# A change to a kernel

A Trainium2 kernel in raw Bass for eight cores. Each change is traced through the code before it is run; then its result is given, and at the end why.

## The inputs

From the reference program:

~~~python
kernel_name = 'mk_seq_preln_d2_jaxref_r8_445b5a'
~~~

The reference program's inputs, by name, type and shape, before any split over the cores:

~~~text
L0_attn_x: float32 [2, 2048, 128]
L0_attn_w_qkv: float32 [128, 384]
L0_attn_w_proj: float32 [128, 128]
L0_attn_b_proj: float32 [128]
L0_ffn_w_gate: float32 [352, 128]
L0_ffn_w_up: float32 [352, 128]
L0_ffn_w_down: float32 [128, 352]
L1_attn_la_wqs: float32 [16, 128, 64]
L1_attn_la_wks: float32 [16, 128, 64]
L1_attn_la_wvs: float32 [16, 128, 64]
L1_attn_la_pw: float32 [1024, 128]
L1_attn_la_pb: float32 [128]
L1_attn_la_g: float32 [128]
L1_attn_la_b: float32 [128]
L1_attn_lf_w1: float32 [128, 512]
L1_attn_lf_b1: float32 [512]
L1_attn_lf_w2: float32 [512, 128]
L1_attn_lf_b2: float32 [128]
L1_attn_lf_g: float32 [128]
L1_attn_lf_b: float32 [128]
L1_attn_sa_wqs: float32 [16, 128, 64]
L1_attn_sa_wks: float32 [16, 128, 64]
L1_attn_sa_wvs: float32 [16, 128, 64]
L1_attn_sa_pw: float32 [1024, 128]
L1_attn_sa_pb: float32 [128]
L1_attn_sa_g: float32 [128]
L1_attn_sa_b: float32 [128]
L1_attn_pf_w1: float32 [128, 512]
L1_attn_pf_b1: float32 [512]
L1_attn_pf_w2: float32 [512, 128]
L1_attn_pf_b2: float32 [128]
L1_attn_pf_g: float32 [128]
L1_attn_pf_b: float32 [128]
L1_ffn_Wqkv: float32 [6, 128, 3072]
L1_ffn_q_scale: float32 [6, 64]
L1_ffn_k_scale: float32 [6, 64]
L1_ffn_Wo: float32 [6, 1024, 128]
L1_ffn_ln_g: float32 [6, 128]
L1_ffn_ln_b: float32 [6, 128]
L1_ffn_W1: float32 [6, 128, 682]
L1_ffn_b1: float32 [6, 682]
L1_ffn_W2: float32 [6, 341, 128]
L1_ffn_b2: float32 [6, 128]
~~~

## The kernel

This version passes the check below. Parts that the changes do not touch are left out, as marked.

~~~python
from contextlib import ExitStack
import concourse.bass as bass
from concourse import mybir
from concourse.alu_op_type import AluOpType as ALU
import numpy as np
F32 = mybir.dt.float32
BF16 = mybir.dt.bfloat16
ACT = mybir.ActivationFunctionType
AX = mybir.AxisListType
P = 128
D = 128
BATCH, SEQ = 2, 2048
NCORES = 8
CPB = NCORES // BATCH
NT = SEQ // P
NTB = NT
CH = 4
NC = NT // CH
CW = CH * P
EPS = 1e-5
W32 = 32
NWIN = SEQ // W32
NTD = 6
# ... lines 24 to 33 left out
HPG = 4
NG0 = H0 // HPG
QC = 512
H, HD = 16, 64
INNER = H * HD
HP = H // 2
# ... lines 40 to 45 left out
NJ2 = len(JW2)
ONE_ROW = 96
def upto(i, per=1, extra=0):
    return max((i + 1) * per + extra, 0)
# ... lines 50 to 52 left out
def has(t, n):
    return 0 <= t < n
# ... lines 55 to 59 left out
    def sb(self, name, shape, dt=F32):
        return self.ctx.enter_context(self.nc.sbuf_tensor(self.tag + name, shape, dt))
    def ps(self, name, shape, dt=F32):
        return self.ctx.enter_context(self.nc.psum_tensor(self.tag + name, shape, dt))
    def sem(self, name):
        self.sems.append(self.nc.alloc_semaphore(name=self.tag + name))
        return self.sems[-1]
# ... lines 67 to 70 left out
def bcast(ap, n):
    return ap.unsqueeze(2).broadcast_to([ap.shape[0], ap.shape[1], n])
# ... lines 73 to 90 left out
        st, mv = k.sb("st", [P, nt, 6]), k.sb("mv", [P, nt, 2])
        sd, rs = k.sb("sd", [P, nt]), k.sb("rs", [P, nt])
        eps = k.sb("eps", [P, 1])
        momented, rooted = k.sem("momented"), k.sem("rooted")
# ... lines 95 to 128 left out
    W = W32
    with ExitStack() as ctx:
        k = Kit(nc, ctx, "C_a_")
        xs = k.sb("xs", [P, 2, P])
        qT = k.sb("qT", [P, HP, P])
        kT = k.sb("kT", [P, HP, P])
        v = k.sb("v", [P, 4, INNER])
        z, pr, pn = k.sb("z", [P, H * W]), k.sb("pr", [P, H * W]), k.sb("pn", [P, H * W])
        pT = k.sb("pT", [P, H, W])
        band = k.sb("band", [P, H, P])
        oT = k.sb("oT", [P, HP, P])
        mx, sm, rs = k.sb("mx", [P, H]), k.sb("sm", [P, H]), k.sb("rs", [P, H])
        pt = k.ps("pt", [P, 2, 512])
        pS = k.ps("pS", [P, 2, 512])
        pO = k.ps("pO", [P, 2, 512])
        pv = k.ps("pv", [P, 2, 512])
        x_T, x_s, t_ps, t_sb = k.sem("x_T"), k.sem("x_s"), k.sem("t_ps"), k.sem("t_sb")
        scored, shifted, exped, scaled, p_T = (k.sem(n) for n in ("scored", "shifted", "exped", "scaled", "p_T"))
        banded, v_ps, v_sb, zeroed = k.sem("banded"), k.sem("v_ps"), k.sem("v_sb"), k.sem("zeroed")
        o_ps, o_sb, y_ps, y_sb = k.sem("o_ps"), k.sem("o_sb"), k.sem("y_ps"), k.sem("y_sb")
# ... lines 149 to 161 left out
            def features(t, c):
                if c == 0:
                    pe.wait_ge(x_s, upto(t))
                pe.wait_ge(t_sb, upto(t, 4, c - 5))
                for i in range(4):
                    col = (c * 4 + i) * P
                    last = nc.tensor.matmul(pt[:, c % 2, i * P:(i + 1) * P], w["wqk"][:, col:col + P], xs[:, t % 2, :],
                                            start=True, stop=True)
                last.then_inc(t_ps, 1)
# ... lines 171 to 184 left out
            def attend(t):
                pe.wait_ge(banded, upto(t))
                pe.wait_ge(v_sb, upto(t, 2))
                pe.wait_ge(o_sb, upto(t - 1))
                for i in range(HP):
                    for r in range(2):
                        col = (2 * i + r) * HD
                        last = nc.tensor.matmul(pO[64 * r:64 * r + 64, i // 4, (i % 4) * P:(i % 4 + 1) * P],
                                                v[:, t % 4, col:col + HD], band[:, r * HP + i, :], start=True, stop=True)
                last.then_inc(o_ps, 1)
# ... lines 195 to 198 left out
                    nc.tensor.matmul(pv[:, c, :], xs[:, t % 2, :], w["wv"][:, c * 512:(c + 1) * 512],
                                     start=True, stop=True).then_inc(v_ps, 1)
            def project(t):
                pe.wait_ge(o_sb, upto(t))
                pe.wait_ge(y_sb, upto(t - 1))
                pe.wait_ge(shifted, upto(min(t + 1, NT - 1)))
                for i in range(HP):
                    last = nc.tensor.matmul(y_bank, oT[:, i, :], w["wo"][:, i, :], start=(i == 0), stop=(i == HP - 1))
                last.then_inc(y_ps, 1)
# ... lines 208 to 299 left out
def moments(nc, dve, st, mv, src, n=CH):
# ... lines 301 to 304 left out
        last = nc.vector.bn_aggr(mv[:, i, :], st[:, i, :])
    return last
def normalise(nc, dve, out, src, mv, sd, rs, n=CH):
# ... lines 308 to 310 left out
        last = nc.vector.tensor_scalar(out[:, i, :], src[:, i, :], mv[:, i, 0:1], rs[:, i:i + 1],
                                       ALU.subtract, ALU.mult)
    return last
def relu_pass(nc, tag, R, w, const, prefetch=(), n_chunks=NC, ch=CH, plain=None):
    AHEAD = min(3, n_chunks)
    NJ = F1 // P
    with ExitStack() as ctx:
        k = Kit(nc, ctx, tag)
        st = k.sb("st", [P, 2, ch, 6])
        mv = k.sb("mv", [P, 2, ch, 2])
        sd = k.sb("sd", [P, 2, ch])
        rs = k.sb("rs", [P, 2, ch])
        xn = k.sb("xn", [P, ch, D])
        x1 = k.sb("x1", [P, AHEAD + 1, ch, D])
        x1T = k.sb("x1T", [P, 2, ch * P])
        hT = k.sb("hT", [P, NJ, ch * P])
# ... lines 327 to 330 left out
        py = k.ps("py", [P, CW])
        momented, rooted, n_sb = k.sem("momented"), k.sem("rooted"), k.sem("n_sb")
        gained, x1_sb, x_ps, x_T = k.sem("gained"), k.sem("x1_sb"), k.sem("x_ps"), k.sem("x_T")
        h_ps, h_sb, y_ps = k.sem("h_ps"), k.sem("h_sb"), k.sem("y_ps")
# ... lines 335 to 451 left out
        st, mv = k.sb("st", [P, CH, 6]), k.sb("mv", [P, CH, 2])
        sd, rs = k.sb("sd", [P, CH]), k.sb("rs", [P, CH])
        xn = k.sb("xn", [P, CH, D])
# ... lines 455 to 462 left out
        momented, rooted, n_sb, n_ps, n_T = (k.sem(n) for n in ("momented", "rooted", "n_sb", "n_ps", "n_T"))
        qk_ps, high, middle, split = k.sem("qk_ps"), k.sem("high"), k.sem("middle"), k.sem("split")
        v_ps, v_sb, ones, eps_set = k.sem("v_ps"), k.sem("v_sb"), k.sem("ones"), k.sem("eps_set")
# ... lines 466 to 487 left out
            def normed_features(c):
                pe.wait_ge(n_sb, upto(c))
                pe.wait_ge(n_T, upto(c - 1))
                for i in range(CH):
                    last = nc.tensor.transpose(pa[:, i * P:(i + 1) * P], xn[:, i, :], const["ident"][:, :])
                last.then_inc(n_ps, 1)
# ... lines 494 to 617 left out
def full_attention_pass(nc, Vc, AO, scratch, stacks, const, fp4):
    qst, kst, vst = stacks["q"], stacks["k"], stacks["v"]
    KT, NQ, NQT, NKB = NTB, SEQ // QC, QC // P, SEQ // 512
    NGRP = NG0
    STEPS = NGRP * NQ
    NU = HPG * NQT * NKB
    K = len(PAIRS) * HD0 + NPART
    with ExitStack() as ctx:
# ... lines 626 to 628 left out
        mx, mr = k.sb("mx", [P, NQT, HPG]), k.sb("mr", [P, NQT, HPG])
        mpart = k.sb("mpart", [P, NQT, HPG, NPART], BF16)
        oS = k.sb("oS", [P, QC])
        rs = k.sb("rs", [P, NQT * HPG])
        pM = k.ps("pM", [P, 3, 512])
        pS = k.ps("pS", [P, 4, 512])
        pO = k.ps("pO", [P, 512])
# ... lines 636 to 638 left out
        s_ps, e_sb, pv_done = k.sem("s_ps"), k.sem("e_sb"), k.sem("pv_done")
        halved, signed = k.sem("halved"), k.sem("signed")
        o_sb, o_tp, o_out = k.sem("o_sb"), k.sem("o_tp"), k.sem("o_out")
# ... lines 642 to 645 left out
        LEAD, OUT_KT, ROW_LAG = 12, 1, 2
# ... lines 647 to 651 left out
        first, rows_due = [], {}
# ... lines 653 to 657 left out
        done = NU + LEAD
# ... lines 659 to 671 left out
        last = []
# ... lines 673 to 678 left out
        def bank(use):
            return pM[:, index[use] % 3, :]
# ... lines 681 to 837 left out
            def output(n):
                act.wait_ge(pv_done, (n + 1) * KT)
                act.wait_ge(o_tp, n)
                nc.scalar.copy(oS[:, :], pO[:, :]).then_inc(o_sb, 1)
# ... lines 842 to 863 left out
            def output(use):
                n = use[1]
                dve.wait_ge(o_tp, n + 1)
                dve.drain()
                o = bank(use).rearrange("p (a d) -> p a d", d=32)
                nc.vector.reciprocal(rs[:, :].unsqueeze(2), o[:, :, HD0:HD0 + 1])
                dve.drain()
                nc.vector.tensor_tensor(out=AO[:, n, :, :], in0=o[:, :, 0:HD0],
                                        in1=bcast(rs[:, :], HD0), op=ALU.mult).then_inc(o_out, 1)
# ... lines 873 to 883 left out
def head_output_pass(nc, AO, R, w, const):
    NQ, NQT = SEQ // QC, QC // P
# ... lines 886 to 889 left out
        pa, py = k.ps("pa", [P, 2, CW]), k.ps("py", [P, 2, CW])
        a_in, a_ps, a_T, y_ps, y_in = (k.sem(n) for n in ("a_in", "a_ps", "a_T", "y_ps", "y_in"))
# ... lines 892 to 894 left out
            def features(c):
                pe.wait_ge(a_in, upto(c))
                pe.wait_ge(a_T, upto(c - 2))
                for i in range(CH):
                    last = nc.tensor.transpose(pa[:, c % 2, i * P:(i + 1) * P], at[:, c % 2, i, :], const["ident"][:, :])
                last.then_inc(a_ps, 1)
# ... lines 901 to 953 left out
    bm, sc, rc, hs = (b[n][:, 0:nb] for n in ("bm", "sc", "rc", "hs"))
    nc.vector.tensor_reduce(bm, x, AX.X, ALU.max, apply_absolute_value=True)
# ... lines 956 to 966 left out
    for mid in (3.5, 2.5):
# ... lines 968 to 971 left out
    for mid in (1.25, 0.75, 0.25):
# ... lines 973 to 975 left out
def fp4_pass(nc, R, fp4, const, prefetch=()):
# ... lines 977 to 988 left out
        st, mv = k.sb("st", [P, CH, 6]), k.sb("mv", [P, CH, 2])
        sd, rs = k.sb("sd", [P, CH]), k.sb("rs", [P, CH])
        xn = k.sb("xn", [P, CH, D])
# ... lines 992 to 1000 left out
        py = k.ps("py", [P, CW])
# ... lines 1002 to 1006 left out
        momented, rooted = k.sem("momented"), k.sem("rooted")
# ... lines 1008 to 1011 left out
        t_ps, t_sb, y_ps, y_in = k.sem("t_ps"), k.sem("t_sb"), k.sem("y_ps"), k.sem("y_in")
# ... lines 1013 to 1212 left out
        self.w = {"wqk": k.sb("wqk", [P, 2 * INNER]), "wv": k.sb("wv", [P, INNER]), "wo": k.sb("wo", [P, HP, D]),
                  "own": k.sb("own", [P, 64]), "pb": k.sb("pb", [P, D])}
# ... lines 1215 to 1234 left out
def across_pass(nc, E, Q, w, const, prefetch):
    NS, G = NT // 2, 4
    W = NWIN
    with ExitStack() as ctx:
        k = Kit(nc, ctx, "C_b_")
        xs = k.sb("xs", [P, 2, 3, P])
        qT = k.sb("qT", [P, HP, P])
        kT = k.sb("kT", [P, 2, HP, P])
        v = k.sb("v", [P, 2, 2, INNER])
        z, pr, pn = k.sb("z", [P, H * W]), k.sb("pr", [P, H * W]), k.sb("pn", [P, H * W])
        pT = k.sb("pT", [P, H, 2, W32])
        band = k.sb("band", [P, 2, H, 64])
        oT = k.sb("oT", [P, HP, P])
        mx, sm, rs = k.sb("mx", [P, H]), k.sb("sm", [P, H]), k.sb("rs", [P, H])
        pj = k.ps("pj", [P, 2, 512])
        pt = k.ps("pt", [P, 2, 512])
        pS = k.ps("pS", [P, 2, 512])
        pO = k.ps("pO", [P, 2, 512])
        x_T, x_s, t_ps, t_sb = k.sem("x_T"), k.sem("x_s"), k.sem("t_ps"), k.sem("t_sb")
        scored, shifted, exped, scaled, p_T = (k.sem(n) for n in ("scored", "shifted", "exped", "scaled", "p_T"))
        banded, v_ps, v_sb, zeroed = k.sem("banded"), k.sem("v_ps"), k.sem("v_sb"), k.sem("zeroed")
        o_ps, o_sb, y_ps, y_sb = k.sem("o_ps"), k.sem("o_sb"), k.sem("y_ps"), k.sem("y_sb")
# ... lines 1257 to 1262 left out
        def heads(ap):
            return ap.rearrange("p (h w) -> p h w", w=W)
        S3 = pS[:, :, :].rearrange("p r (h w) -> p (r h) w", w=W)
        C_BANK, X_BANK, Y_BANK = [0, 1, 1, 0, 1, 0], 1, 0
        @block.tensor
        def _(pe):
# ... lines 1269 to 1284 left out
                    last = nc.tensor.matmul(pt[:, C_BANK[c], i * P:(i + 1) * P], w["wqk"][:, col:col + P],
                                            xs[:, s % 2, c // 2, :], start=True, stop=True)
                last.then_inc(t_ps, 1)
            def scores(s, r):
                if r == 0:
                    pe.wait_ge(t_sb, upto(s, NF))
                    pe.wait_ge(shifted, upto(s - 1))
                for i in range(HP):
                    for g in range(G):
                        last = nc.tensor.matmul(
                            pS[W32 * g:W32 * g + W32, r, i * W:(i + 1) * W], qT[64 * r:64 * r + 64, i, W32 * g:W32 * g + W32],
                            kT[64 * r:64 * r + 64, g // 2, i, W * (g % 2):W * (g % 2) + W], start=True, stop=True,
                            skip_group_check=True)
                if r == 1:
                    last.then_inc(scored, 1)
# ... lines 1300 to 1304 left out
            def attend(s):
# ... lines 1306 to 1316 left out
            def project(s):
                pe.wait_ge(o_sb, upto(s))
                if s + 2 < NS:
                    pe.wait_ge(t_sb, upto(s + 2, NF, -NF + 1))
                else:
                    pe.wait_ge(t_sb, upto(NS - 1, NF))
                    pe.wait_ge(y_sb, upto(s - 1))
                for i in range(HP):
                    last = nc.tensor.matmul(pt[:, Y_BANK, 0:D], oT[:, i, :], w["wo"][:, i, :],
                                            start=(i == 0), stop=(i == HP - 1))
                last.then_inc(y_ps, 1)
            x_transposes(0)
            for s in range(NS + 2):
                now, one, two = (has(s - i, NS) for i in range(3))
# ... lines 1331 to 1345 left out
        def _(act):
            def make_band(s, half):
# ... lines 1348 to 1351 left out
                for g in (2 * half, 2 * half + 1):
                    j = g % 2
                    for kb in range(2):
                        rows = 64 * j + W32 * kb
# ... lines 1356 to 1438 left out
class RotaryWeights:
# ... lines 1440 to 1455 left out
    def output(self, l):
        return [(self.wo[:, :, :], self.a["L1_ffn_Wo"][l].rearrange("(c p) n -> p c n", p=P))]
    def feed(self, l):
# ... lines 1459 to 1465 left out
        for j, m in enumerate(JW2):
            for o, t in ((0, self.b1a), (F2, self.b1g)):
                moves.append((t[0:m, j:j + 1], b1[o + P * j:o + P * j + m].unsqueeze(1)))
# ... lines 1469 to 1479 stand in the diff
    last_of = [max(u for u, (l, _) in enumerate(items) if l == layer) for layer in range(DEPTH)]
    first_of = [min(u for u, (l, _) in enumerate(items) if l == layer) for layer in range(DEPTH)]
    here = [sets[l % 2] for l, _ in items]
    tile = [t for _, t in items]
# ... lines 1484 to 1491 stand in the diff
        z = k.sb("z", [P, H * W])
        pr = k.sb("pr", [P, H * W])
        pn = k.sb("pn", [P, H * W])
        pT = k.sb("pT", [P, H, 2, W32])
        band = k.sb("band", [P, H, P])
        edge = k.sb("edge", [P, H, W32])
# ... lines 1498 to 1509 stand in the diff
        pt = k.ps("pt", [P, 2, 512])
# ... lines 1511 to 1529 stand in the diff
            return len(turn) * (t + lag[use]) + place[use]
        def bank(use, t):
            return pt[:, slot(use, t) % 2, :]
        def bank_read(eng, use, t):
            s = slot(use, t) - 2
            while s >= -len(turn):
                before, back = turn[s % len(turn)]
                u = s // len(turn) - back
                if has(u, n_items):
                    if before[0] == "c":
                        eng.wait_ge(t_sb, upto(u, 4, int(before[1]) - 3))
# ... lines 1541 to 1544 left out
        def heads(ap):
            return ap.rearrange("p (h w) -> p h w", w=W)
        S3 = pS[:, :, :].rearrange("p r (h w) -> p (r h) w", w=W)
# ... lines 1548 to 1559 left out
        def _(sp):
            for l in range(1, DEPTH):
                for part, moves in enumerate(loads(l)):
# ... lines 1563 to 1569 stand in the diff
                        else:
                            sp.wait_ge(f_ps, upto(done))
                    for to, src in moves:
                        sp.dma_start(to, src).then_inc(w_in[part][l % 2], 16)
        @block.tensor
        def _(pe):
            def x_transpose(t):
                l, i = items[t]
                if l:
                    pe.wait_ge(f_sb, upto(items.index((l - 1, i))))
                bank_read(pe, "x", t)
                nc.tensor.transpose(bank("x", t)[:, 0:P], R[:, i, :], const["ident"][:, :]).then_inc(x_T, 1)
            def qk_chunk(t, c):
# ... lines 1583 to 1592 stand in the diff
                pe.wait_ge(normed, upto(t, 4, c - 3))
                for i in range(4):
                    last = nc.tensor.transpose(bank(f"c{c}", t)[:, i * P:(i + 1) * P], qn[:, c, i * P:(i + 1) * P],
                                               const["ident"][:, :])
                last.then_inc(t_ps, 1)
            def scores(t, r):
                if r == 0:
                    pe.wait_ge(t_sb, upto(t, 4))
                    pe.wait_ge(k_next, upto(t - 1))
# ... lines 1602 to 1610 stand in the diff
                        last = nc.tensor.matmul(
                            pS[lo:lo + W32, r, i * W:(i + 1) * W], qT[64 * r:64 * r + 64, i, lo:lo + W32],
                            kT[64 * r:64 * r + 64, t % 2, i, lo:lo + W], start=False, stop=True, skip_group_check=True)
                if r == 1:
                    last.then_inc(scored, 1)
            def attend(t):
                if t == 0:
                    pe.wait_ge(zeroed, 1)
                pe.wait_ge(banded, upto(t))
                pe.wait_ge(pool_banded, upto(t))
                pe.wait_ge(v_sb, upto(min(t + 2, n_items - 1), 2))
                for at in range(HP // 2):
                    four = [(r * HP + i, slice((2 * i + r) * HD, (2 * i + r + 1) * HD),
                             pO[64 * r:64 * r + 64, i // 4, at * P:(at + 1) * P]) for i in (at, at + HP // 2) for r in range(2)]
                    for h, cols, o in four:
                        nc.tensor.matmul(o, v[:, t % 4, cols], band[:, h, :], start=True, stop=False, skip_group_check=True)
                    for h, cols, o in four:
# ... lines 1628 to 1640 stand in the diff
                bank_read(pe, "out", t)
                for i in range(HP):
                    last = nc.tensor.matmul(bank("out", t)[:, 0:D], oT[:, i, :], here[t].wo[:, i, :],
                                            start=(i == 0), stop=(i == HP - 1))
                last.then_inc(y_ps, 1)
            def shift_rows(t):
                pe.wait_ge(y_sb, upto(t))
# ... lines 1648 to 1655 left out
            def normed_features(t):
                pe.wait_ge(n_sb, upto(t))
                bank_read(pe, "normed", t)
                nc.tensor.transpose(bank("normed", t)[:, 0:P], xn[:, :], const["ident"][:, :]).then_inc(n_ps, 1)
            def hidden(t):
# ... lines 1661 to 1663 left out
                for part, (o, done) in enumerate(((F2, gate_ps), (0, a_ps))):
# ... lines 1665 to 1667 left out
                    last.then_inc(done, 1)
            def down(t):
                pe.wait_ge(h_sb, upto(t, NJ2))
                bank_read(pe, "down", t)
                for j in range(NJ2):
                    m = P if j < NJ2 - 1 else ONE_ROW + 1
                    last = nc.tensor.matmul(bank("down", t)[:, 0:D], hT[0:m, j, :], here[t].w2[0:m, j, :],
# ... lines 1675 to 1722 stand in the diff
                if c == 0:
                    act.wait_ge(scored, upto(t - 1))
# ... lines 1725 to 1734 stand in the diff
                act.wait_ge(p_T, upto(t))
                act.wait_ge(o_ps, upto(t - 1))
                for q, own in [(q, True) for q in range(POOL_BANDS, WPT)] + [(q, False) for q in range(WPT)]:
                    last = nc.scalar.copy(*band_copy(q, own))
                last.then_inc(banded, 1)
            def gelu(t):
                wait_weights(act, 2, t)
                act.wait_ge(gate_ps, upto(t))
                act.wait_ge(h_sb, upto(t - 1, NJ2))
                for j, m in enumerate(JW2):
                    nc.scalar.activation(gl[0:m, j, :], pS[0:m, 0, j * P:(j + 1) * P], ACT.Gelu,
                                         bias=here[t].b1g[0:m, j:j + 1]).then_inc(gate_sb, 1)
            def gain(t):
                wait_weights(act, 2, t)
                act.wait_ge(n_ps, upto(t))
# ... lines 1750 to 1829 stand in the diff
                dve.wait_ge(f_ps, upto(t - 1))
                for j, m in enumerate(JW2):
                    dve.wait_ge(gate_sb, upto(t, NJ2, j - 2))
# ... lines 1833 to 1897 stand in the diff
                wait_weights(pool, 0, t)
                pool.wait_ge(rotated, upto(t - 2, 4))
                nc.gpsimd.tensor_tensor(out=rot[:, t % 2, :], in0=tab["rot"][:, tile[t], :],
                                        in1=here[t].qk_scale[:, :], op=ALU.mult).then_inc(rot_ready, 1)
            def rotated_sum(t, c):
                pool.wait_ge(rotated, upto(t, 4, c - 3))
                a = qc[:, c, :].rearrange("p (h e d) -> p h e d", e=2, d=32)
                b = qs[:, c, :].rearrange("p (h e d) -> p h e d", e=2, d=32)
                for e in range(2):
                    last = nc.gpsimd.tensor_tensor(out=a[:, :, e, :], in0=a[:, :, e, :],
                                                   in1=b[:, :, 1 - e, :], op=ALU.add)
                last.then_inc(added, 1)
            def make_band(t):
                pool.wait_ge(p_T, upto(t))
                pool.wait_ge(o_ps, upto(t - 1))
                for q in range(POOL_BANDS):
                    pool.drain()
# ... lines 1915 to 1920 stand in the diff
                last = nc.gpsimd.memset(buffer, 0.0)
# ... lines 1922 to 1944 stand in the diff
    order = nc.dram_tensor("reorder", (SEQ, D), F32).ap()
    with ExitStack() as ctx:
        k = Kit(nc, ctx, "")
        stored = k.sem("stored")
        X = k.sb("X", [P, NT, D])
# ... lines 1950 to 1954 left out
        tables = rotary_tables(rk)
# ... lines 1956 to 1970 left out
def host_tables(s):
# ... lines 1972 to 1974 left out
    half = np.arange(0, HD, 2, dtype=f32)
# ... lines 1976 to 1979 left out
    scale = base[None, :] ** ((p[:, None] - P // 2) / 16.0)
    cos = np.cos(freqs.astype(np.float64)).reshape(NTD, P, 32)
    sin = np.sin(freqs.astype(np.float64)).reshape(NTD, P, 32)
    rot = np.zeros((P, NTD, 256))
# ... lines 1984 to 1987 left out
    mask = np.zeros((P, NTD, 2 * W32))
    i, j = (p % W32)[:, None], (np.arange(2 * W32) - W32)[None, :]
    mask[:] = np.where((i < j) | (i > j + W32), -1e30, 0.0)[:, None, :]
# ... lines 1991 to 2001 stand in the diff
        "c_ident": np.eye(P, dtype=f32),
# ... lines 2003 to 2008 stand in the diff
        "c_own64": own.astype(f32),
        "c_own32": own32.astype(f32),
    }
def kernel(**inputs):
# ... lines 2013 to 2028 left out
    for core in range(NCORES):
# ... lines 2030 to 2032 left out
        rows = min((NTD - 1) * P, SEQ - start)
        y[b, start + skip:start + rows] = result.results[core]["out"][skip:rows]
    return y
~~~

## The check

Each version is built for the chip and then run in the instruction-level simulator with its race detector on. The run must end, and the outputs must be finite and agree with the reference within bounds. A version can fail by a data race, a semaphore race, a deadlock, NaN or inf, wrong values, a read of memory that it has not written, or a refusal by the build. The simulator fills memory that was never written with NaN and refuses most reads of bytes that still belong to an earlier tile. The race detector takes semaphore waits and drains, with what follows from them, as order. Queue order serves between TensorE's matmuls and transposes, except in the row-tile case below; on another engine it does not order a compute instruction's write after an earlier compute instruction's read, whatever the distance. It also counts as data races, when nothing orders them, two engines on one PSUM bank and 32-partition quadrant, reads included; two matmuls from different row tiles of one tiling mode into one bank and quadrant; and two Pool instructions in which different Q7 cores both read or both write the same 16 partitions, the cores being counted from each operand's start partition. A wait on an engine's compute instruction covers its earlier compute instructions. Most reads of SBUF or PSUM bytes last written under another tensor's name are refused, padding included.

## Change 1, to the kernel above

~~~diff
--- before.py
+++ after.py
@@ -1469,11 +1469,11 @@
         return moves
 def rotary_tables(k):
     return {"mask": k.sb("mask", [P, NTD, 64], BF16), "kfac": k.sb("kfac", [P, 1]), "inner": k.sb("inner", [P, NTD]),
-            "rot": k.sb("rot", [P, NTD, 4 * HD]), "shift": k.sb("shift", [P, 3, P])}
+            "rot": k.sb("rot", [P, NTD, 4 * HD]), "shift": k.sb("shift", [P, 3, P]), "spread": k.sb("spread", [P, P], BF16)}
 def table_moves(tables, a):
     return [(tables["mask"][:, :, :], a["c_mask"]), (tables["kfac"][:, :], a["c_kfac"]),
             (tables["inner"][:, :], a["c_inner"]), (tables["rot"][:, :, :], a["c_rot"]),
-            (tables["shift"][:, :, :], a["c_shift"])]
+            (tables["shift"][:, :, :], a["c_shift"]), (tables["spread"][:, :], a["c_spread"])]
 def rotary_stage(nc, R, sets, tab, const):
     items = [(l, t) for l in range(DEPTH) for t in range(0 if l < EARLY else 1, NTD)]
     n_items = len(items)
@@ -1484,8 +1484,7 @@
     W, SCALE = 2 * W32, 8.0
     with ExitStack() as ctx:
         k = Kit(nc, ctx, "D_")
-        xs = k.sb("xs", [P, 2, P])
-        carry = k.sb("carry", [P, 2])
+        xs = k.sb("xs", [P, 2, P + 1])
         qT = k.sb("qT", [P, HP, P])
         kT = k.sb("kT", [P, 2, HP, W32 + P])
         v = k.sb("v", [P, 4, INNER])
@@ -1498,12 +1497,14 @@
         oT = k.sb("oT", [P, HP, P])
         mx, sm, rs = k.sb("mx", [P, H]), k.sb("sm", [P, H]), k.sb("rs", [P, H])
         sq = k.sb("sq", [P, 2, 512])
-        ss, nr, rn = k.sb("ss", [P, 2 * H]), k.sb("nr", [P, 2 * H]), k.sb("rn", [P, 2 * H])
+        ss, ls = k.sb("ss", [P, 2 * H]), k.sb("ls", [P, 2 * H])
+        rn, rc = k.sb("rn", [P, 2 * H]), k.sb("rc", [P, 2 * H])
+        tiny = k.sb("tiny", [P, 1])
         qc, qs, qn = k.sb("qc", [P, 4, 512]), k.sb("qs", [P, 4, 512]), k.sb("qn", [P, 4, 512])
         rot = k.sb("rot_q", [P, 2, 256])
         mid = k.sb("mid", [P, 4, D])
         st, mv = k.sb("st", [P, 6]), k.sb("mv", [P, 2])
-        sd, ri = k.sb("sd", [P, 1]), k.sb("ri", [P, 1])
+        lv, ri = k.sb("lv", [P, 1]), k.sb("ri", [P, 1])
         xn, xnT = k.sb("xn", [P, D]), k.sb("xnT", [P, P])
         gl, hT = k.sb("gl", [P, NJ2, P]), k.sb("hT", [P, NJ2, P])
         pj = k.ps("pj", [P, 2, 512])
@@ -1511,19 +1512,19 @@
         pS = k.ps("pS", [P, 2, 512])
         pO = k.ps("pO", [P, 2, 512])
         x_T, x_s, projected, squared = k.sem("x_T"), k.sem("x_s"), k.sem("projected"), k.sem("squared")
-        rotated, added, clamped, rooted = k.sem("rotated"), k.sem("added"), k.sem("clamped"), k.sem("rooted")
-        inverted, normed, rot_ready = k.sem("inverted"), k.sem("normed"), k.sem("rot_ready")
+        rotated, added, summed, logged = k.sem("rotated"), k.sem("added"), k.sem("summed"), k.sem("logged")
+        inverted, normed, rot_ready, carried = k.sem("inverted"), k.sem("normed"), k.sem("rot_ready"), k.sem("carried")
         t_ps, t_sb, k_next, scored = k.sem("t_ps"), k.sem("t_sb"), k.sem("k_next"), k.sem("scored")
         shifted, exped, scaled, p_T = k.sem("shifted"), k.sem("exped"), k.sem("scaled"), k.sem("p_T")
         banded, pool_banded, v_ps, v_sb = k.sem("banded"), k.sem("pool_banded"), k.sem("v_ps"), k.sem("v_sb")
         o_ps, o_sb, y_ps, y_sb = k.sem("o_ps"), k.sem("o_sb"), k.sem("y_ps"), k.sem("y_sb")
-        s_ps, momented, ln_rooted, n_sb = k.sem("s_ps"), k.sem("momented"), k.sem("ln_rooted"), k.sem("n_sb")
+        s_ps, momented, ln_inverted, n_sb = k.sem("s_ps"), k.sem("momented"), k.sem("ln_inverted"), k.sem("n_sb")
         n_ps, n_T, gate_ps, gate_sb = k.sem("n_ps"), k.sem("n_T"), k.sem("gate_ps"), k.sem("gate_sb")
         a_ps, h_sb, f_ps, f_sb = k.sem("a_ps"), k.sem("h_sb"), k.sem("f_ps"), k.sem("f_sb")
-        zeroed = k.sem("zeroed")
+        zeroed, preset = k.sem("zeroed"), k.sem("preset")
         w_in = [[k.sem(f"{part}_in{i}") for i in range(2)] for part in ("projections", "output", "feed")]
         block = ctx.enter_context(nc.Block())
-        turn = [("c0", 1), ("c1", 1), ("c2", 1), ("c3", 1), ("down", 4), ("shift", 3), ("x", -1), ("normed", 3), ("out", 2)]
+        turn = [("normed", 4), ("c0", 1), ("c1", 1), ("c2", 1), ("out", 3), ("c3", 1), ("down", 4), ("shift", 3), ("x", -1)]
         place = {use: i for i, (use, _) in enumerate(turn)}
         lag = dict(turn)
         def slot(use, t):
@@ -1563,7 +1564,7 @@
                     if l >= 2:
                         done = last_of[l - 2]
                         if part == 0:
-                            sp.wait_ge(projected, upto(done, 4))
+                            sp.wait_ge(v_ps, upto(done, 2))
                             sp.wait_ge(rot_ready, upto(done))
                         elif part == 1:
                             sp.wait_ge(y_ps, upto(done))
@@ -1583,10 +1584,11 @@
                 if c == 0:
                     wait_weights(pe, 0, t)
                     pe.wait_ge(x_s, upto(t))
+                    pe.wait_ge(carried, upto(t))
                 before = (t, c - 2) if c >= 2 else (t - 1, c + 2)
                 pe.wait_ge(squared, upto(before[0], 4, before[1] - 3))
                 pe.wait_ge(rotated, upto(before[0], 4, before[1] - 3))
-                nc.tensor.matmul(pj[:, c % 2, :], xs[:, t % 2, :], here[t].wqk[:, c * 512:(c + 1) * 512],
+                nc.tensor.matmul(pj[:, c % 2, :], xs[:, t % 2, 0:P], here[t].wqk[:, c * 512:(c + 1) * 512],
                                  start=True, stop=True).then_inc(projected, 1)
             def qk_features(t, c):
                 bank_read(pe, f"c{c}", t)
@@ -1602,9 +1604,11 @@
                     pe.wait_ge(shifted, upto(t - 1))
                     if has(t - 3, n_items):
                         pe.wait_ge(h_sb, upto(t - 3, NJ2))
-                nc.tensor.matmul(pS[:, r, :], const["identb"][:, :],
-                                 tab["mask"][:, tile[t]:tile[t] + 1, :].broadcast_to([P, HP, W]),
-                                 start=True, stop=False, skip_group_check=True)
+                    for half in range(2):
+                        rows = slice(64 * half, 64 * half + 64)
+                        nc.tensor.matmul(pS[:, half, :], tab["spread"][rows, :],
+                                         tab["mask"][rows, tile[t]:tile[t] + 1, :].broadcast_to([64, HP, W]),
+                                         start=True, stop=False, skip_group_check=True)
                 for i in range(HP):
                     for q in range(WPT):
                         lo = W32 * q
@@ -1628,13 +1632,13 @@
                         last = nc.tensor.matmul(o[:, 0:W32], v[:, (t - 1) % 4, cols], edge[:, h, :],
                                                 start=False, stop=True, skip_group_check=True)
                 last.then_inc(o_ps, 1)
-            def v_chunks(t):
-                pe.wait_ge(o_sb, upto(t - 3))
+            def v_chunk(t, c):
+                if c == 0:
+                    pe.wait_ge(o_sb, upto(t - 3))
                 if t < 3:
                     pe.wait_ge(v_sb, upto(t - 1, 2))
-                for c in range(2):
-                    nc.tensor.matmul(pO[:, c, :], xs[:, t % 2, :], here[t].wv[:, c * 512:(c + 1) * 512],
-                                     start=True, stop=True).then_inc(v_ps, 1)
+                nc.tensor.matmul(pO[:, c, :], xs[:, t % 2, 0:P], here[t].wv[:, c * 512:(c + 1) * 512],
+                                 start=True, stop=True).then_inc(v_ps, 1)
             def project(t):
                 wait_weights(pe, 1, t)
                 pe.wait_ge(o_sb, upto(t))
@@ -1675,48 +1679,52 @@
                                             start=(j == 0), stop=(j == NJ2 - 1))
                 last.then_inc(f_ps, 1)
             x_transpose(0)
-            qk_chunk(0, 0)
-            qk_chunk(0, 1)
             for t in range(n_items + 4):
                 now, one, two, three, four = (has(t - i, n_items) for i in range(5))
+                if now:
+                    qk_chunk(t, 0)
+                if three:
+                    attend(t - 3)
+                if four:
+                    normed_features(t - 4)
+                if now:
+                    qk_chunk(t, 1)
+                if one:
+                    qk_features(t - 1, 0)
                 if four:
                     hidden(t - 4)
                 if one:
-                    qk_features(t - 1, 0)
                     qk_features(t - 1, 1)
                 if now:
-                    v_chunks(t)
+                    v_chunk(t, 0)
                 if one:
                     qk_features(t - 1, 2)
+                if now:
+                    qk_chunk(t, 2)
+                if three:
+                    project(t - 3)
+                if now:
+                    qk_chunk(t, 3)
+                if one:
                     qk_features(t - 1, 3)
                 if now:
-                    qk_chunk(t, 2)
-                    qk_chunk(t, 3)
-                if one:
-                    scores(t - 1, 0)
+                    v_chunk(t, 1)
                 if four:
                     down(t - 4)
                 if three:
                     shift_rows(t - 3)
                 if one:
-                    scores(t - 1, 1)
+                    scores(t - 1, 0)
                 if has(t + 1, n_items):
                     x_transpose(t + 1)
-                if two:
-                    attend(t - 2)
-                if has(t + 1, n_items):
-                    qk_chunk(t + 1, 0)
-                    qk_chunk(t + 1, 1)
-                if three:
-                    normed_features(t - 3)
-                if two:
-                    project(t - 2)
+                if one:
+                    scores(t - 1, 1)
         @block.scalar
         def _(act):
             def square(t, c):
                 act.wait_ge(projected, upto(t, 4, c - 3))
                 before = (t, c - 2) if c >= 2 else (t - 1, c + 2)
-                act.wait_ge(rotated, upto(before[0], 4, before[1] - 3))
+                act.wait_ge(summed, upto(before[0], 4, before[1] - 3))
                 nc.scalar.activation(sq[:, c % 2, :], pj[:, c % 2, :], ACT.Square).then_inc(squared, 1)
             def features(t, c):
                 act.wait_ge(t_ps, upto(t, 4, c - 3))
@@ -1725,10 +1733,9 @@
                 src = bank(f"c{c}", t).rearrange("p (a n) -> p a n", n=P)
                 dst = (qT[:, 4 * c:4 * c + 4, :] if c < 2 else kT[:, t % 2, 4 * (c - 2):4 * (c - 2) + 4, W32:])
                 nc.scalar.copy(dst, src).then_inc(t_sb, 1)
-            def v_copies(t):
-                for c in range(2):
-                    act.wait_ge(v_ps, upto(t, 2, c - 1))
-                    nc.scalar.copy(v[:, t % 4, c * 512:(c + 1) * 512], pO[:, c, :]).then_inc(v_sb, 1)
+            def v_copy(t, c):
+                act.wait_ge(v_ps, upto(t, 2, c - 1))
+                nc.scalar.copy(v[:, t % 4, c * 512:(c + 1) * 512], pO[:, c, :]).then_inc(v_sb, 1)
             def make_band(t):
                 if t == 0:
                     act.wait_ge(zeroed, 1)
@@ -1750,80 +1757,100 @@
                 act.wait_ge(a_ps, upto(t - 1))
                 nc.scalar.activation(xnT[:, :], bank("normed", t)[:, 0:P], ACT.Identity, scale=here[t].g[:, 0:1],
                                      bias=here[t].b[:, 0:1]).then_inc(n_T, 1)
-            square(0, 0)
-            square(0, 1)
+            def exps(t):
+                act.wait_ge(shifted, upto(t))
+                act.wait_ge(scaled, upto(t - 1))
+                nc.scalar.activation(pr[:, :], z[:, :], ACT.Exp, scale=SCALE).then_inc(exped, 1)
+            def output(t):
+                act.wait_ge(o_ps, upto(t))
+                act.wait_ge(y_ps, upto(t - 1))
+                nc.scalar.copy(oT[:, :, :].rearrange("p h q -> p (h q)"),
+                               pO[:, :, :].rearrange("p a b -> p (a b)")).then_inc(o_sb, 1)
+            def next_keys(t):
+                act.wait_ge(t_sb, upto(t, 4))
+                nc.scalar.activation(kT[:, (t + 1) % 2, :, 0:W32], kT[:, t % 2, :, P:P + W32], ACT.Copy,
+                                     scale=tab["kfac"][:, 0:1]).then_inc(k_next, 1)
+            def inverse_norms(t, u):
+                if has(t, n_items):
+                    act.wait_ge(summed, upto(t, 4))
+                    nc.scalar.activation(ls[:, :], ss[:, :], ACT.Ln, bias=tiny[:, 0:1]).then_inc(logged, 1)
+                if has(u, n_items):
+                    act.wait_ge(momented, upto(u))
+                    nc.scalar.activation(lv[:, :], mv[:, 1:2], ACT.Ln, bias=const["eps"][:, 0:1])
+                act.drain()
+                if has(t, n_items):
+                    act.wait_ge(normed, upto(t - 1, 4))
+                    nc.scalar.activation(rn[:, :], ls[:, :], ACT.Exp, scale=-0.5).then_inc(inverted, 1)
+                if has(u, n_items):
+                    act.wait_ge(n_sb, upto(u - 1))
+                    nc.scalar.activation(ri[:, :], lv[:, :], ACT.Exp, scale=-0.5).then_inc(ln_inverted, 1)
+            act.wait_ge(preset, 1)
             for t in range(n_items + 4):
                 now, one, two, three, four = (has(t - i, n_items) for i in range(5))
+                if now:
+                    square(t, 0)
+                if two:
+                    exps(t - 2)
+                if four:
+                    gain(t - 4)
+                if three:
+                    output(t - 3)
+                if two:
+                    next_keys(t - 2)
                 if one:
                     features(t - 1, 0)
+                if now:
+                    square(t, 1)
+                if one:
                     features(t - 1, 1)
                 if four:
                     gelu(t - 4)
                 if one:
                     features(t - 1, 2)
-                    features(t - 1, 3)
                 if now:
                     square(t, 2)
+                    v_copy(t, 0)
                     square(t, 3)
-                    v_copies(t)
+                if one:
+                    features(t - 1, 3)
                 if two:
                     make_band(t - 2)
                 if now:
-                    act.wait_ge(clamped, upto(t))
-                    nc.scalar.activation(nr[:, :], ss[:, :], ACT.Sqrt).then_inc(rooted, 1)
-                if three:
-                    act.wait_ge(momented, upto(t - 3))
-                    nc.scalar.activation(sd[:, :], mv[:, 1:2], ACT.Sqrt, bias=const["eps"][:, 0:1]).then_inc(ln_rooted, 1)
-                if one:
-                    act.wait_ge(shifted, upto(t - 1))
-                    act.wait_ge(scaled, upto(t - 2))
-                    nc.scalar.activation(pr[:, :], z[:, :], ACT.Exp, scale=SCALE).then_inc(exped, 1)
-                if two:
-                    act.wait_ge(o_ps, upto(t - 2))
-                    act.wait_ge(y_ps, upto(t - 3))
-                    nc.scalar.copy(oT[:, :, :].rearrange("p h q -> p (h q)"),
-                                   pO[:, :, :].rearrange("p a b -> p (a b)")).then_inc(o_sb, 1)
-                if has(t + 1, n_items):
-                    square(t + 1, 0)
-                    square(t + 1, 1)
-                if three:
-                    gain(t - 3)
-                if one:
-                    act.wait_ge(t_sb, upto(t - 1, 4))
-                    nc.scalar.activation(kT[:, t % 2, :, 0:W32], kT[:, (t - 1) % 2, :, P:P + W32], ACT.Copy,
-                                         scale=tab["kfac"][:, 0:1]).then_inc(k_next, 1)
+                    v_copy(t, 1)
+                if now or three:
+                    inverse_norms(t, t - 3)
         @block.vector
         def _(dve):
-            nc.vector.memset(carry[:, :], 0.0)
+            nc.vector.memset(tiny[:, :], 1e-32)
             nc.vector.memset(kT[:, 0, :, 0:W32], 0.0)
             nc.vector.memset(hT[64:128, NJ2 - 1, :], 0.0)
             dve.drain()
-            nc.vector.memset(hT[ONE_ROW:ONE_ROW + 1, NJ2 - 1, :], 1.0)
+            nc.vector.memset(hT[ONE_ROW:ONE_ROW + 1, NJ2 - 1, :], 1.0).then_inc(preset, 1)
             def x_shift(t):
-                p, i, x = t % 2, tile[t], bank("x", t)
+                p, x = t % 2, bank("x", t)
                 dve.wait_ge(x_T, upto(t))
                 dve.wait_ge(v_ps, upto(t - 2, 2))
-                nc.vector.tensor_tensor(out=xs[64:128, p, 0:1], in0=carry[64:128, 1 - p:2 - p],
-                                        in1=tab["inner"][64:128, i:i + 1], op=ALU.mult)
-                nc.vector.tensor_copy(carry[64:128, p:p + 1], x[64:128, P - 1:P])
-                nc.vector.tensor_copy(xs[0:64, p, :], x[0:64, 0:P])
-                nc.vector.tensor_copy(xs[64:128, p, 1:P], x[64:128, 0:P - 1])
-                dve.drain().then_inc(x_s, 1)
+                dve.wait_ge(carried, upto(t - 1))
+                nc.vector.tensor_copy(xs[0:64, p, 0:P], x[0:64, 0:P])
+                nc.vector.tensor_copy(xs[64:128, p, 1:P + 1], x[64:128, 0:P]).then_inc(x_s, 1)
             def rotate(t, c):
                 if c == 0:
                     dve.wait_ge(rot_ready, upto(t))
                 dve.wait_ge(projected, upto(t, 4, c - 3))
-                dve.wait_ge(squared, upto(t, 4, c - 3))
                 dve.wait_ge(added, upto(t - 1, 4, c - 3))
                 dve.wait_ge(normed, upto(t - 1, 4, c - 3))
                 src = pj[:, c % 2, :].rearrange("p (h d) -> p h d", d=HD)
                 table = rot[:, t % 2, 128 * (c // 2):128 * (c // 2) + 128]
                 for d, o in ((qc, 0), (qs, HD)):
-                    nc.vector.tensor_tensor(
+                    last = nc.vector.tensor_tensor(
                         out=d[:, c, :].rearrange("p (h d) -> p h d", d=HD), in0=src,
                         in1=table[:, o:o + HD].unsqueeze(1).broadcast_to([P, 8, HD]), op=ALU.mult)
+                last.then_inc(rotated, 1)
+            def sum_squares(t, c):
+                dve.wait_ge(squared, upto(t, 4, c - 3))
+                dve.wait_ge(logged, upto(t - 1))
                 nc.vector.tensor_reduce(ss[:, 8 * c:8 * c + 8], sq[:, c % 2, :].rearrange("p (h d) -> p h d", d=HD),
-                                        AX.X, ALU.add).then_inc(rotated, 1)
+                                        AX.X, ALU.add).then_inc(summed, 1)
             def gate(t):
                 wait_weights(dve, 2, t)
                 dve.wait_ge(a_ps, upto(t))
@@ -1833,65 +1860,77 @@
                     nc.vector.scalar_tensor_tensor(out=hT[0:m, j, :], in0=pS[0:m, 1, j * P:(j + 1) * P],
                                                    scalar=here[t].b1a[0:m, j:j + 1], in1=gl[0:m, j, :],
                                                    op0=ALU.add, op1=ALU.mult).then_inc(h_sb, 1)
+            def shift_maxima(t):
+                dve.wait_ge(scored, upto(t))
+                nc.vector.tensor_reduce(mx[:, :], S3, AX.X, ALU.max)
+                dve.drain()
+                dve.wait_ge(exped, upto(t - 1))
+                nc.vector.tensor_tensor(out=heads(z[:, :]), in0=S3, in1=bcast(mx[:, :], W),
+                                        op=ALU.subtract).then_inc(shifted, 1)
+            def normalise_rows(t):
+                dve.wait_ge(ln_inverted, upto(t))
+                dve.wait_ge(n_ps, upto(t - 1))
+                nc.vector.tensor_scalar(xn[:, :], bank("shift", t)[:, 0:D], mv[:, 0:1], ri[:, 0:1],
+                                        ALU.subtract, ALU.mult).then_inc(n_sb, 1)
+            def sums(t):
+                dve.wait_ge(exped, upto(t))
+                nc.vector.tensor_reduce(sm[:, :], heads(pr[:, :]), AX.X, ALU.add)
+                dve.drain()
+                nc.vector.reciprocal(rs[:, :], sm[:, :])
+            def probabilities(t):
+                dve.drain()
+                nc.vector.tensor_tensor(out=heads(pn[:, :]), in0=heads(pr[:, :]), in1=bcast(rs[:, :], W),
+                                        op=ALU.mult).then_inc(scaled, 1)
+                dve.drain()
+                dve.wait_ge(banded, upto(t - 1))
+                dve.wait_ge(pool_banded, upto(t - 1))
+                nc.vector.transpose(pT[:, :, :, :].rearrange("p h a b -> p (h a b)"), pn[:, :]).then_inc(p_T, 1)
+            def attended(t):
+                dve.wait_ge(y_ps, upto(t))
+                dve.wait_ge(s_ps, upto(t - 3))
+                nc.vector.tensor_tensor(out=mid[:, t % 4, :], in0=R[:, tile[t], :],
+                                        in1=bank("out", t)[:, 0:D], op=ALU.add).then_inc(y_sb, 1)
+            def fed(t):
+                dve.wait_ge(f_ps, upto(t))
+                nc.vector.tensor_tensor(out=R[:, tile[t], :], in0=mid[:, t % 4, :],
+                                        in1=bank("down", t)[:, 0:D], op=ALU.add).then_inc(f_sb, 1)
+            def row_moments(t):
+                dve.wait_ge(s_ps, upto(t))
+                nc.vector.bn_stats(st[:, :], bank("shift", t)[:, 0:D])
+                dve.drain()
+                nc.vector.bn_aggr(mv[:, :], st[:, :]).then_inc(momented, 1)
             for t in range(-1, n_items + 4):
                 now, one, two, three, four = (has(t - i, n_items) for i in range(5))
+                if two:
+                    shift_maxima(t - 2)
+                if four:
+                    normalise_rows(t - 4)
                 if now:
                     rotate(t, 0)
+                    sum_squares(t, 0)
+                if two:
+                    sums(t - 2)
+                if now:
                     rotate(t, 1)
+                    sum_squares(t, 1)
+                if two:
+                    probabilities(t - 2)
+                if three:
+                    attended(t - 3)
                 if four:
                     gate(t - 4)
                 if now:
                     rotate(t, 2)
+                    sum_squares(t, 2)
+                if four:
+                    fed(t - 4)
+                if now:
                     rotate(t, 3)
-                    dve.drain()
-                    nc.vector.tensor_scalar(ss[:, :], ss[:, :], 1e-24, None, ALU.max).then_inc(clamped, 1)
-                if four:
-                    dve.wait_ge(f_ps, upto(t - 4))
-                    nc.vector.tensor_tensor(out=R[:, tile[t - 4], :], in0=mid[:, (t - 4) % 4, :],
-                                            in1=bank("down", t - 4)[:, 0:D], op=ALU.add).then_inc(f_sb, 1)
-                if three:
-                    dve.wait_ge(s_ps, upto(t - 3))
-                    nc.vector.bn_stats(st[:, :], bank("shift", t - 3)[:, 0:D])
-                    dve.drain()
-                    nc.vector.bn_aggr(mv[:, :], st[:, :]).then_inc(momented, 1)
-                if one:
-                    dve.wait_ge(scored, upto(t - 1))
-                    nc.vector.tensor_reduce(mx[:, :], S3, AX.X, ALU.max)
-                    dve.drain()
-                    dve.wait_ge(exped, upto(t - 2))
-                    nc.vector.tensor_tensor(out=heads(z[:, :]), in0=S3, in1=bcast(mx[:, :], W),
-                                            op=ALU.subtract).then_inc(shifted, 1)
+                    sum_squares(t, 3)
                 if has(t + 1, n_items):
                     x_shift(t + 1)
-                if now:
-                    dve.wait_ge(rooted, upto(t))
-                    nc.vector.reciprocal(rn[:, :], nr[:, :]).then_inc(inverted, 1)
                 if three:
-                    dve.wait_ge(ln_rooted, upto(t - 3))
-                    nc.vector.reciprocal(ri[:, :], sd[:, :])
-                if three:
-                    dve.drain()
-                    dve.wait_ge(n_ps, upto(t - 4))
-                    nc.vector.tensor_scalar(xn[:, :], bank("shift", t - 3)[:, 0:D], mv[:, 0:1], ri[:, 0:1],
-                                            ALU.subtract, ALU.mult).then_inc(n_sb, 1)
-                if one:
-                    dve.wait_ge(exped, upto(t - 1))
-                    nc.vector.tensor_reduce(sm[:, :], heads(pr[:, :]), AX.X, ALU.add)
-                    dve.drain()
-                    nc.vector.reciprocal(rs[:, :], sm[:, :])
-                    dve.drain()
-                    nc.vector.tensor_tensor(out=heads(pn[:, :]), in0=heads(pr[:, :]), in1=bcast(rs[:, :], W),
-                                            op=ALU.mult).then_inc(scaled, 1)
-                if one:
-                    dve.drain()
-                    dve.wait_ge(banded, upto(t - 2))
-                    dve.wait_ge(pool_banded, upto(t - 2))
-                    nc.vector.transpose(pT[:, :, :, :].rearrange("p h a b -> p (h a b)"), pn[:, :]).then_inc(p_T, 1)
-                if two:
-                    dve.wait_ge(y_ps, upto(t - 2))
-                    dve.wait_ge(s_ps, upto(t - 5))
-                    nc.vector.tensor_tensor(out=mid[:, (t - 2) % 4, :], in0=R[:, tile[t - 2], :],
-                                            in1=bank("out", t - 2)[:, 0:D], op=ALU.add).then_inc(y_sb, 1)
+                    row_moments(t - 3)
         @block.gpsimd
         def _(pool):
             def tables(t):
@@ -1915,6 +1954,16 @@
                     last = nc.gpsimd.tensor_copy(*band_copy(q, True))
                 last.then_inc(pool_banded, 1)
                 pool.drain()
+            def carry(t):
+                pool.wait_ge(v_ps, upto(t - 2, 2))
+                pool.wait_ge(x_s, upto(t - 1))
+                pool.drain()
+                nc.gpsimd.tensor_tensor(out=xs[64:128, t % 2, 0:1], in0=xs[64:128, (t - 1) % 2, P:P + 1],
+                                        in1=tab["inner"][64:128, tile[t]:tile[t] + 1], op=ALU.mult).then_inc(carried, 1)
+                pool.drain()
+            nc.gpsimd.memset(xs[:, 1, P:P + 1], 0.0)
+            pool.drain()
+            carry(0)
             tables(0)
             for buffer in (band[:, :, :], edge[:, :, :], v[:, 3, :]):
                 pool.drain()
@@ -1922,23 +1971,29 @@
             last.then_inc(zeroed, 1)
             pool.drain()
             for t in range(n_items + 2):
+                now, two = has(t, n_items), has(t - 2, n_items)
+                if now:
+                    rotated_sum(t, 0)
+                    rotated_sum(t, 1)
+                if two:
+                    make_band(t - 2)
                 if has(t + 1, n_items):
                     tables(t + 1)
-                for c in range(4):
-                    if has(t, n_items):
-                        rotated_sum(t, c)
-                    if c == 1 and has(t - 2, n_items):
-                        make_band(t - 2)
-                if not has(t, n_items):
+                    carry(t + 1)
+                if not now:
                     continue
+                rotated_sum(t, 2)
+                rotated_sum(t, 3)
+                pool.wait_ge(inverted, upto(t))
+                nc.gpsimd.tensor_scalar(rc[:, :], rn[:, :], 1e12, None, ALU.min)
+                pool.drain()
                 pool.wait_ge(added, upto(t, 4))
-                pool.wait_ge(inverted, upto(t))
                 pool.wait_ge(t_ps, upto(t - 1, 4))
                 for c in range(4):
                     nc.gpsimd.tensor_tensor(
                         out=qn[:, c, :].rearrange("p (h d) -> p h d", d=HD),
                         in0=qc[:, c, :].rearrange("p (h d) -> p h d", d=HD),
-                        in1=bcast(rn[:, 8 * c:8 * c + 8], HD), op=ALU.mult).then_inc(normed, 1)
+                        in1=bcast(rc[:, 8 * c:8 * c + 8], HD), op=ALU.mult).then_inc(normed, 1)
 def preln_program(nc, a, out):
     parts = {"q": nc.dram_tensor("q_parts", (NPART, P, SEQ), BF16).ap(),
              "k": nc.dram_tensor("k_parts", (H0, NPART * HD0, SEQ), BF16).ap()}
@@ -1991,11 +2046,14 @@
     inner = np.ones((P, NTD))
     for t in np.flatnonzero(place[::P] == 0):
         mask[:W32, t, :W32] = -1e30
+        mask[64:64 + W32, t, :W32] = -1e30
         inner[:, t] = 0.0
     shift = np.zeros((P, 3, P))
     shift[p[:-1], 0, p[1:]] = 1.0
     shift[P - 1, 1, 0] = 1.0
     shift[P - 1, 2, 0] = inner[0, 1]
+    first = np.arange(P) < W32
+    spread = np.where(((p % 64) < W32)[:, None], first[None, :], ~first[None, :]) * (p[:, None] % W32 == np.arange(P)[None, :] % W32)
     own = (p[:, None] % W32 == np.arange(NWIN)[None, :])
     own32 = (p[:, None] % 32 == np.arange(32)[None, :])
     return {
@@ -2003,6 +2061,7 @@
         "c_identb": np.eye(P).astype(bf16),
         "c_rot": rot.astype(f32),
         "c_mask": mask.astype(bf16),
+        "c_spread": spread.astype(bf16),
         "c_kfac": np.tile(base ** (P / 16.0), 4).astype(f32)[:, None],
         "c_inner": inner.astype(f32),
         "c_shift": shift.astype(f32),
~~~

### Trace

1. The hunks, in order.
- `rotary_tables`/`table_moves`: new BF16 table `spread` [P, P] and its DMA.
- Buffers: `xs` widens to P+1 and `carry` goes. `nr`, `sd` become `ls`, `rc`, `tiny`, `lv`.
- Semaphores: `summed`, `logged`, `carried`, `ln_inverted`, `preset` replace `clamped`, `rooted`, `ln_rooted`. `turn` is reordered with new lags for `normed` and `out`.
- The weight reload waits on `v_ps` instead of `projected`.
- PE: `carried` wait, mask through `spread` in two 64-row halves, `v_chunk` split, new schedule.
- ACT: `square` waits `summed`; new `exps`, `output`, `next_keys`, and `inverse_norms` by Ln and Exp.
- DVE: `x_shift` has two copies; `rotate` drops its `squared` wait; `sum_squares` is separate; stages are reordered.
- Pool: `carry(t)`, and a clamp of `rn` into `rc`.
- Host: mask rows 64..95 are also closed for first tiles; `spread` is built.

2. Mask values. For column q<32, `spread` is 1 only in row 64·half+q. For q≥32 it is 1 only in row 64·half+32+q%32. `mask` depends on p%32, apart from the closed first window. The added line `mask[64:64 + W32, t, :W32] = -1e30` gives half 1 the same closed rows. Both halves therefore yield the old mask.

3. Are there two row tiles in one bank? The mask of half 0 uses rows 0..63 and writes `pS[:, 0, :]`; half 1 uses rows 64..127 and writes `pS[:, 1, :]`. The score matmuls for r read `qT[64 * r:...]` and write bank r. Each bank sees one row tile per tile's scores. Bank 1's mask is now issued at r=0, after the waits on `shifted` and `h_sb`, which cover both banks' readers. `start=True` clears bank r, then the scores add. No later `start=True` hits bank 1 before `scores(t, 1)`, because `x_transpose` writes `pt`. This holds.

4. `turn` against the PE order. Trip t issues normed(t-4), c0, c1, c2 (t-1), out(t-3), c3(t-1), down(t-4), shift(t-3), x(t+1). The list and its lags agree. x(0) has slot -1, bank 1; x(1) has slot 8, bank 0. c0(0) has slot 10 and goes back to slot 8, x with u=1, which finishes at `x_s` ≥ 2 if the unseen tail of `bank_read` maps "x" to `x_s`. c1(0), slot 11, walks back to slot -1. Lines 1541 to 1544 are left out, so that mapping is not visible. The slot sequence itself is consistent.

5. `xs` and `carry`. `memset(xs[:, 1, P:P + 1])`, drain, then `carry(0)` reads slot 1 column P and writes slot 0 column 0. `x_shift(1)` overwrites slot 1 column P only after `carried` ≥ 1. In a middle trip, `carry(5)` waits for `v_ps` ≥ 8 (tile 3's readers of slot 1 have finished, since `v_chunk(3, 1)` is issued after all its `qk_chunk`s) and for `x_s` ≥ 5. Its write to column 0 is disjoint from the `x_shift(5)` write to columns 1..P. PE waits on both `x_s` and `carried`. The core mapping shifts with start partition 64, and drains stand before and after. Ordered.

6. Norms. Ln(ss+1e-32) is finite at ss=0, and Exp then gives about 1e16, which is capped by `1e12, None, ALU.min`. `act.drain()` separates Ln and Exp. `tiny` is set before `preset`, which ACT awaits. `ss` is rewritten only after `logged` of t-1, and `rn` only after `normed` of t-1. The next write of `rc` lies beyond drains in `carry` or `make_band`. Finite and ordered.

7. Readers of `pj`. `square(t, c)` on ACT waits `projected`, then `summed` for `before`, and reads `pj[:, c % 2, :]`. `rotate(t, c)` on DVE reads the same `pj[:, c % 2, :]`, all 128 partitions. The old line `dve.wait_ge(squared, upto(t, 4, c - 3))` is removed from it. Does another wait stand in?
- Trip 0, c=0: ACT needs `preset` ≥ 1, `projected` ≥ 1, `summed` ≥ 0. DVE needs `rot_ready` ≥ 1, `projected` ≥ 1, `added` ≥ max((-1+1)·4-3, 0) = 0, and `normed` ≥ 0.
- `preset` comes from a memset ahead of both. `rot_ready` comes from Pool, which does not depend on `squared`.
- `square(0, 0)` does not wait for `rotated(0, 0)`. `squared` is awaited only in `sum_squares`, which is after `rotate`.
So ACT and DVE may both read bank 0 of `pj`, in all four quadrants, with nothing between them.

8. A middle trip, t=5, c=2: ACT waits `projected` ≥ 23 and `summed` ≥ 21; DVE waits `projected` ≥ 23, `added` ≥ 19, `normed` ≥ 19. `squared` for (5, 2) would be 23. DVE has passed `sum_squares(5, 1)`, hence `squared` ≥ 22 only. ACT reaches `square(5, 2)` with no wait on `rotated` 23. The pair is unordered again, and every chunk repeats it. The Trainium skill's PSUM page counts ScalarE-read with VectorE-read on one bank and quadrant as a collision, and the check names reads as included.

9. Is the next write of `pj` safe? `qk_chunk` waits both `squared` and `rotated` of `before`, so the PE write is ordered. Only the read pair is open.

10. Circular waits. `attend(t-3)` needs `banded`, `pool_banded` and v of t-1, all from trip t-1. `scores(t-1)` needs `shifted` and `k_next` of t-2, produced early in trip t on DVE and ACT, `shifted` from `scored` of trip t-1. `inverse_norms(t, t-3)` needs `row_moments(t-3)`, which follows `shift_rows`. `normalise_rows(t-4)` waits `ln_inverted` from the previous trip. No cycle appears.

11. `v_chunk(t, 0)` waits `o_sb` of t-3 before overwriting `pO`; the `v_copy` reads of t-1 are covered by `attend`'s `v_sb` wait, or for t<3 by the explicit one. The `st` rewrite in the tail is ordered through `ln_inverted`. Operands look legal: Pool takes SBUF only, and both `spread` and the mask are BF16.

12. Weighing. Values, build and progress look sound from the printed lines. The one fault is certain on the first tile: ACT's `Square` and DVE's rotation multiply read one `pj` bank after the same `projected` wait, with no mutual order. The forecast is a data race by PSUM bank conflict, met first at `square(0, 0)` against `rotate(0, 0)`.

Verdict before the run: it fails with a data race (chance of passing: 4 in 100).

### Result

The version failed with a data race.

~~~text
PsumBankConflict: PSUM bank conflict (core 0): DVE READ(D_pj) and the earlier Activation READ(D_pj) both use PSUM bank 0, partitions 0-31, and nothing orders them: the earlier instruction is Activation instruction #1243 and engine DVE is only synchronized with Activation instructions through #1242.
Prior Instruction I-23819 : ACT Activation wait:S[D_summed]>=0 out=[dt.float32@D_sq_set:[[1024, 128], [1, 512]]] in=[dt.float32@D_pj_set:[[1024, 128], [1, 512]], 0, 1, 0] func=ActivationFunctionType.Square  update:S[D_squared]++1
Current Instruction I-25703 : DVE TensorTensor wait:S[D_normed]>=0 out=[dt.float32@D_qc_set:[[2048, 128], [1, 512]]] in=[dt.float32@D_pj_set:[[1024, 128], [1, 512]], dt.float32@D_rot_q_set:[[512, 128], [0, 8], [1, 64]]] op=AluOpType.mult 
~~~

## Trying a fix

Steps 7 and 8 found it: `square(0, 0)` on ACT (#1243, I-23819) and the multiply of `rotate(0, 0)` on DVE (I-25703) both read `D_pj` bank 0. DVE knows ACT only through #1242. `rotate` must again await `squared` for its own chunk before its first read.

~~~diff
--- before.py
+++ after.py
@@ -1838,4 +1838,5 @@
                     dve.wait_ge(rot_ready, upto(t))
                 dve.wait_ge(projected, upto(t, 4, c - 3))
+                dve.wait_ge(squared, upto(t, 4, c - 3))
                 dve.wait_ge(added, upto(t - 1, 4, c - 3))
                 dve.wait_ge(normed, upto(t - 1, 4, c - 3))
~~~

Each DVE read of `pj` now follows ACT's `Square` of the same chunk. No cycle arises: `square(t, c)` waits only for `projected` and for `summed` of the chunk two earlier, and `sum_squares(t, c)` already awaited the same `squared` count right after `rotate`. No buffer or semaphore is added. The remaining risk is a second fault in the large reordering, chiefly in the left-out tail of `bank_read` or the waits of `hidden`, which the first message may have hidden. Chance of passing: 86 in 100.

The patched version passed the check.

The run confirms that the restored wait closes the fault and leaves no other that the simulator reports; the patched version was not run on a chip. It cures the fault. It gives up the removal of `rotate`'s `squared` wait, and with it the overlap of both `pj` reads. "`rotate` must again await" is too strong: a `rotated` wait for the same chunk in `square` would also order the pair, though no run tested it.

## Why change 1 failed

The deciding rule is that two engines on one PSUM bank and quadrant need an order, reads included. It comes from the check, and from the Trainium skill's PSUM page. Before the change, `dve.wait_ge(squared, upto(t, 4, c - 3))` stood in `rotate`, ahead of the multiplies. On a chip, overlapping reads would be harmful: that page reports `PSUM_COLLISION` and wrong data.

The trace in hindsight. Step 7 decided it: it listed both engines' waits for chunk 0 and found that DVE awaits `squared` only after its read of the bank. Its words "awaited only in `sum_squares`" hold for DVE alone, since PE awaits `squared` in `qk_chunk`, as step 9 says; that wait does not order the two reads of one chunk. Step 8's counts for t=5, c=2 recount as written, and so do step 4's slots -1, 8, 10 and 11 and step 5's `v_ps` ≥ 8 and `x_s` ≥ 5. Deciding steps 7 and 8 hold.

Step 4 rested on left-out lines, the tail of `bank_read`. The patched version passes with all the other edits kept, so within the simulator that doubt is settled, and steps 3, 5, 6, 10 and 11 met no contradiction.

To carry over. When a wait is moved from one helper to a later one on the same engine, list every access between the old and new place. A wait that seems to serve only the later read of `sq` may also keep two engines' reads of one PSUM bank apart.
